# A change to a kernel

A Trainium2 kernel in raw Bass. Each change is traced through the code before it is run; then its result is given, and at the end why.

## The inputs

From the reference program:

~~~python
kernel_name = 'mk_adj_resnorm_d4_adj_r2_8c9fa1'
~~~

The reference program's inputs, by name, type and shape:

~~~text
x: float32 [16, 512, 256]
adj: int32 [16, 512, 512]
L0_gnn_w: float32 [256, 256]
L0_gnn_a1: float32 [256, 1]
L0_gnn_a2: float32 [256, 1]
L1_gnn_attn_w: float32 [3, 512]
L1_gnn_attn_b: float32 [3]
L1_gnn_W1: float32 [3, 256, 1024]
L1_gnn_b1: float32 [3, 1024]
L1_gnn_W2: float32 [3, 1024, 256]
L1_gnn_b2: float32 [3, 256]
L1_gnn_g1: float32 [3, 256]
L1_gnn_beta1: float32 [3, 256]
L1_gnn_g2: float32 [3, 256]
L1_gnn_beta2: float32 [3, 256]
L2_gnn_W: float32 [256, 256]
L2_gnn_a: float32 [512, 1]
L3_gnn_Wq: float32 [256, 256]
L3_gnn_Wk: float32 [256, 256]
L3_gnn_Wv: float32 [256, 256]
L3_gnn_Wo: float32 [256, 256]
~~~

## The kernel

This version passes the check below. Parts that the changes do not touch are left out, as marked.

~~~python
from contextlib import ExitStack
import concourse.bass as bass
from concourse import mybir
F32 = mybir.dt.float32
BF16 = mybir.dt.bfloat16
F32R = mybir.dt.float32r
I32 = mybir.dt.int32
ALU = mybir.AluOpType
ACT = mybir.ActivationFunctionType
P = 128
MASKED = 1e30
LOWEST = -3e38
# ... lines 13 to 16 left out
SLOTS = 2
class Batch:
    def __init__(self, it, ahead):
        self.it, self.ahead = it, ahead
# ... lines 21 to 26 left out
class Events:
    def __init__(self, sems, events, first=0):
        self.sems, self.first, self.places, total = sems, first, {}, 0
        for key, count in events:
# ... lines 31 to 33 left out
    def index(self, key, n=0):
        return self.places[key][n]
    def value(self, it, key, n=0):
        return it.times(self.per_batch, self.first + self.places[key][n] + 1)
def build(nc, x, adj, w0, a01, a02, attn_w, attn_b, w1, b1, w2, b2, g1, beta1, g2, beta2,
          w2g, a2g, wq, wk, wv, wo, out):
    B, N, D = x.shape
    L, _, F = w1.shape
    NT = N // P
    DC = D // P
    FC = F // P
    FQ = FC // 4
    HN = N // 2
    HT = NT // 2
    NH = 8
    DK = D // NH
    HPC = P // DK
    DA = D + 2
    PAIRS = B // SLOTS
    L1K = [f"L1.{l}" for l in range(L)]
    GRAPH = ["L0", "L2"]
    ATT = ["L0"] + L1K + ["L2"]
# ... lines 56 to 62 stand in the diff
        ("ending", "L1.2", "f103"), ("middle", "L0", "exp0 mx1"), ("ending", "L1.2", "f200"),
        ("middle", "L0", "exp1 pT0 pT1"), ("ending", "L1.2", "f110"), ("middle", "L0", "agg0"),
# ... lines 65 to 75 left out
        ("ending", "L2", "pT0 tk2 kp2 pT1"), ("middle", "L1.0", "f112"), ("ending", "L2", "agg0 tk3"),
        ("middle", "L1.0", "f203"), ("ending", "L2", "kp3 pT2 pT3 sum0"), ("middle", "L1.0", "f113"),
# ... lines 78 to 109 stand in the diff
    def half_batch(middle, other, after, ending=True, starting=True):
        place = {"middle": (middle, 0), "ending": (other, after), "starting": (other, after + 1)}
# ... lines 112 to 121 left out
    with ExitStack() as ctx:
        def sb(name, shape, dt=F32):
            return ctx.enter_context(nc.sbuf_tensor(name, shape, dt))
        def pair(name, shape, dt=F32):
            return [sb(f"{name}_{s}", shape, dt) for s in range(SLOTS)]
        def sem(name):
            return ctx.enter_context(nc.semaphore(name))
        def signal(name, events, first=0):
            return Events([sem(f"{name}_{s}") for s in range(SLOTS)], events, first)
# ... lines 131 to 149 left out
        wv_sb = sb("wv_sb", [P, DC, D])
        wo_sb = sb("wo_sb", [P, DC, D])
# ... lines 152 to 158 stand in the diff
        XT = pair("XT", [P, DC, N])
        V = pair("V", [P, NT, DA])
# ... lines 161 to 167 stand in the diff
        neg_max = pair("neg_max", [P, NT])
        head_min = pair("head_min", [P, NK])
        den = pair("den", [P, NT])
        rden = pair("rden", [P, NT])
# ... lines 172 to 180 left out
        def chunks(ap):
            return ap.rearrange("p a b -> p (a b)").rearrange("p (c n) -> p c n", c=DC)
        def rows_of(ap):
            return ap.rearrange("p a b -> p (a b)").rearrange("p (t n) -> p t n", n=N)
        q_sb = [chunks(R[s][:]) for s in range(SLOTS)]
        k_sb = [chunks(X[s][:]) for s in range(SLOTS)]
# ... lines 187 to 198 stand in the diff
                for s in range(SLOTS)]
        acc = [[ctx.enter_context(nc.psum_tensor(f"acc_{s}_{i}", [P, HT, D], F32)) for i in range(2)]
               for s in range(SLOTS)]
        def flat(bank):
            return bank[:].rearrange("p a b -> p (a b)")
        WEIGHTS = ["L0"] + L1K + ["L2"]
# ... lines 205 to 211 stand in the diff
        masked = signal("masked", [("L0", 3)])
        uses = [("xT L0", DC), ("v L0", NT), ("bc L0", 1), ("pT L0", NT)]
        for k in L1K:
            uses += [(f"xT0 {k}", DC), (f"xT1 {k}", DC), (f"s {k}", 1)] if k == L1K[0] else []
            uses += [(f"bc {k}", 1), (f"pT {k}", NT)]
# ... lines 217 to 224 stand in the diff
        filled = [[sem(f"filled_{s}_{i}") for i in range(2)] for s in range(SLOTS)]
# ... lines 226 to 241 stand in the diff
        summed = signal("summed", [(k, NT) for k in ATT])
        max_done = signal("max_done", [(k, NT) for k in ATT])
        neg_row_ready = signal("neg_row_ready", [("L2", NT)])
        edge_step = signal("edge_step", [("L0", 2)])
        topk_step = signal("topk_step", [("L2", 3 * NT)])
        lrelu_done = signal("lrelu_done", [(k, NT) for k in ATT])
# ... lines 248 to 254 stand in the diff
        elu_done = signal("elu_done", [(k, 2) for k in GRAPH])
        norms = [("L0", 2)] + [(k + c, 2) for k in L1K for c in (" h", " x")][:-1]
# ... lines 257 to 261 left out
        rstd_ready = signal("rstd_ready", norms)
        normed = signal("normed", norms)
# ... lines 264 to 270 stand in the diff
        class Use:
            def __init__(self, s, it, key, n=0):
                i = turn.index(key, n)
                self.bank = work[s][i % 2]
                self.filled, self.evacuated = filled[s][i % 2], evacuated[s][i % 2]
                self.turn = it.times(per_bank, i // 2 + 1)
        class HeadUse:
            def __init__(self, s, it, place, name):
                if place < 2:
                    self.bank = flat(acc[s][place])
                    self.filled, self.filled_at = acc_filled[place].sems[s], acc_filled[place].value(it, name)
                    self.evacuated, self.done = acc_evacuated[place].sems[s], acc_evacuated[place].value(it, name)
                    self.free = acc_evacuated[place].value(it, name) - 1
                else:
# ... lines 285 to 290 stand in the diff
            return range(half * HT, (half + 1) * HT)
        def half_rows(half):
# ... lines 293 to 314 left out
        def _(sp):
            n_loads = {k: 0 for k in WEIGHTS}
            def load(key, dst, src):
                sp.dma_start(dst, src).then_inc(loaded[key], 16)
# ... lines 319 to 323 left out
            def load_x(s, it):
                sp.dma_start(HX[s][:], x[it.times(SLOTS, s)].rearrange("(t p) d -> p t d", p=P)).then_inc(x_in.sems[s], 16)
            def row(src):
                return src.rearrange("(o d) one -> o (d one)", o=1)
            for s in range(SLOTS):
                sp.sem_inc(sent.sems[s], 32)
# ... lines 330 to 356 left out
                load("L2", dst[:], src.rearrange("(c p) n -> p c n", p=P))
            assert n_loads == N_LOADS
# ... lines 359 to 367 stand in the diff
                    hold(sp, "sync")
# ... lines 369 to 392 stand in the diff
                walk(it + 1, to_b, stages)
            walk(PAIRS - 1, closing, stages)
            for s in range(SLOTS):
                sp.wait_ge(sent.sems[s], sent.value(Batch(PAIRS - 1, 0), "L3", 2 * 16 - 1))
        @block.gpsimd
        def _(pool):
# ... lines 399 to 406 left out
            pool.memset(head_rows[:], 1.0).then_inc(consts, 1)
# ... lines 408 to 411 left out
            pool.affine_select(out=head_rows[:], in_=head_rows[:], compare_op=ALU.is_ge, fill=0.0, base=0,
                               pattern=[[1, P]], channel_multiplier=-DK).then_inc(consts, 1)
            pool.wait_ge(consts, N_CONSTS - 1)
            pool.affine_select(out=head_rows[:], in_=head_rows[:], compare_op=ALU.is_ge, fill=0.0, base=DK - 1,
                               pattern=[[-1, P]], channel_multiplier=DK).then_inc(consts, 1)
# ... lines 417 to 437 left out
                def stage(s, it, key):
                    rsqrt(s, it, key + " h" if key in L1K else key, half)
                return stage
            def h_affine(half):
                def stage(s, it, key):
                    if key in L1K:
                        affine(s, it, key + " h", half, R[s], g1_sb, c1_sb)
                return stage
            def after_xsum(half):
                def stage(s, it, key):
                    rsqrt(s, it, key + " x", half)
                return stage
            def after_x(half):
                def stage(s, it, key):
                    if key == L1K[-1]:
                        rsqrt(s, it, "L1", half)
# ... lines 454 to 467 left out
                        last.then_inc(x1_shifted.sems[s], 1)
                return stage
# ... lines 470 to 477 stand in the diff
                      "ysum0": after_sum(0), "ysum1": after_sum(1)}
            walk_opening(opening, stages, wait_weights)
# ... lines 480 to 484 left out
        def _(dve):
# ... lines 486 to 491 left out
            def wait_weights(key):
                dve.wait_ge(loaded[key], 16 * N_LOADS[key])
                hold(dve)
                if key == "L0":
                    fold_sources(w0_sb, [PT2[:, 0, half, 0:D] for half in range(2)], 0)
                    dve.wait_ge(folded[key], 2 * DC)
                    dve.tensor_scalar(w0_sb[:, :, D], w0_sb[:, :, D], -1.0, None, ALU.mult).then_inc(folded[key], 1)
                elif key == "L2":
                    fold_sources(wg_sb, [PT2[:, 0, 2 + half, :] for half in range(2)], DC)
                else:
                    l = L1K.index(key)
                    dve.tensor_tensor(c1_sb[:, l], c1_sb[:, l], PT2[:, 1, l, 0:D], ALU.add).then_inc(folded[key], 1)
                    bias = PT2[:, 1, 3, l:l + 1].broadcast_to([P, NT])
                    if l == 0:
                        dve.tensor_scalar(aw_sb[:, :, 0], aw_sb[:, :, 0], -1.0, None, ALU.mult).then_inc(folded[key], 1)
                        dve.memset(ab_sb[:, l], 0.0).then_inc(folded[key], 1)
                        dve.wait_ge(folded[key], 3)
                        dve.tensor_scalar(ab_sb[:, l, :, 0], bias, -1.0, None, ALU.mult).then_inc(folded[key], 1)
# ... lines 510 to 531 left out
                dve.wait_ge(adj_in.sems[s], adj_in.value(it, "L0", 15))
                dve.tensor_scalar(pos0[s][:], pos1[s][:], 0.0, MASKED, ALU.is_equal, ALU.mult).then_inc(masked.sems[s], 1)
                dve.wait_ge(masked.sems[s], masked.value(it, "L0", 0))
                dve.tensor_copy(pos1[s][:], pos0[s][:]).then_inc(masked.sems[s], 1)
                dve.wait_ge(masked.sems[s], masked.value(it, "L0", 1))
# ... lines 537 to 540 left out
                dve.wait_ge(masked.sems[s], masked.value(it, "L0", 2))
            def x_transposed(half):
                def stage(s, it, key):
                    cols = slice(0, N) if half is None else slice(half * HN, (half + 1) * HN)
                    u = Use(s, it, f"xT {key}" if half is None else f"xT{half} {key}", 1)
                    dve.wait_ge(u.filled, u.turn)
                    there, here = XT[s][:, 1, cols], u.bank[:, 0:cols.stop - cols.start]
                    dve.tensor_copy(there, here).then_inc(u.evacuated, 1)
# ... lines 549 to 587 left out
                                                 ALU.max if key == "L2" else ALU.min).then_inc(lrelu_done.sems[s], 1)
# ... lines 589 to 599 left out
                dve.wait_ge(edge_step.sems[s], edge_step.value(it, "L0", 0))
                dve.reciprocal(edge_nan[s][:], has_edge[s][:]).then_inc(edge_step.sems[s], 1)
                dve.wait_ge(edge_step.sems[s], edge_step.value(it, "L0", 1))
# ... lines 603 to 609 left out
                    dve.wait_ge(topk_step.sems[s], topk_step.value(it, "L2", 3 * t))
                    hold(dve)
                    dve.match_replace(left, top[s][:, t, 0:8], T[s][:, t, :], LOWEST).then_inc(topk_step.sems[s], 1)
                    dve.wait_ge(topk_step.sems[s], topk_step.value(it, "L2", 3 * t + 1))
# ... lines 614 to 617 left out
                def stage(s, it, key):
                    dve.wait_ge(topk_step.sems[s], topk_step.value(it, "L2", 3 * t + 2))
                    hold(dve)
                    dve.wait_ge(exp_done.sems[s], exp_done.value(it, key, t))
                    dve.scalar_tensor_tensor(T[s][:, t, :], T[s][:, t, :], top[s][:, t, TOPK - 1:TOPK],
                                             weight_tile(s, t), ALU.is_ge, ALU.mult).then_inc(kept.sems[s], 1)
# ... lines 624 to 680 left out
                def stage(s, it, key):
                    if key in L1K:
                        normalize(s, it, key + " h", half, HX[s])
                    else:
                        normalize(s, it, key, half, X[s] if key == "L3" else X1[s])
                return stage
            def h_transposed(half):
                def stage(s, it, key):
                    l = L1K.index(key)
                    u = Use(s, it, f"hT{half} {key}", 1)
                    dve.wait_ge(u.filled, u.turn)
                    dve.tensor_scalar(XT[s][:, 1, half * HN:(half + 1) * HN], u.bank[:, 0:HN], g1t_sb[:, l, 1:2],
                                      beta1t_sb[:, l, 1:2], ALU.mult, ALU.add).then_inc(u.evacuated, 1)
                return stage
            def after_ffn(half):
                def stage(s, it, key):
                    at = half_rows(half)
                    dve.wait_ge(affine_done.sems[s], affine_done.value(it, key + " h", half))
                    dve.wait_ge(acc_filled[half].sems[s], acc_filled[half].value(it, key + " ffn"))
                    dve.tensor_tensor(R[s][:, at, :], acc[s][half][:], R[s][:, at, :], ALU.add).then_inc(sum_ready.sems[s], 1)
                    statistics(s, it, key + " x", half)
                    dve.sem_inc(acc_evacuated[half].sems[s], 1)
# ... lines 703 to 713 left out
                    dve.wait_ge(x1_shifted.sems[s], x1_shifted.value(it, "L1"))
# ... lines 715 to 721 left out
            def keys(m):
                def stage(s, it, key):
                    u = Use(s, it, "k L3", m)
                    dve.wait_ge(u.filled, u.turn)
                    dve.tensor_copy(k_sb[s][:, m, :], u.bank[:]).then_inc(u.evacuated, 1)
                return stage
# ... lines 728 to 738 stand in the diff
                        use = HeadUse(s, it, r, f"scores {q}")
                        dve.tensor_tensor_reduce(score_tile(s, n), use.bank, pos0[s][:, half * HT + i, :], 1.0, HIGHEST,
# ... lines 741 to 778 stand in the diff
                    for t in tiles(half):
# ... lines 780 to 803 left out
        def _(act):
# ... lines 805 to 807 left out
            def x_transposed(half):
                def stage(s, it, key):
                    cols = slice(0, N) if half is None else slice(half * HN, (half + 1) * HN)
                    u = Use(s, it, f"xT {key}" if half is None else f"xT{half} {key}", 0)
                    act.wait_ge(u.filled, u.turn)
                    there, here = XT[s][:, 0, cols], u.bank[:, 0:cols.stop - cols.start]
                    act.activation(there, here, ACT.Copy).then_inc(u.evacuated, 1)
                return stage
            def projected(half):
                def stage(s, it, key):
                    for t in tiles(half):
                        u = Use(s, it, "v L0", t) if key == "L0" else Use(s, it, f"v{half} {key}", t % HT)
                        act.wait_ge(u.filled, u.turn)
                        w = D if key == "L3" else DA
                        act.activation(V[s][:, t, 0:w], u.bank[:, 0:w], ACT.Copy).then_inc(u.evacuated, 1)
# ... lines 823 to 838 left out
                        to = weight_tile(s, t) if key == "L2" else T[s][:, t, :]
# ... lines 840 to 845 left out
                def stage(s, it, key):
                    u = Use(s, it, f"pT {key}", t)
                    act.wait_ge(u.filled, u.turn)
                    act.activation(PT[s][:, :, t * P:(t + 1) * P], u.bank[:].rearrange("p (j n) -> p j n", j=NT), ACT.Copy)\
                        .then_inc(u.evacuated, 1)
# ... lines 851 to 863 left out
            def h_transposed(half):
                def stage(s, it, key):
                    l = L1K.index(key)
                    u = Use(s, it, f"hT{half} {key}", 0)
                    act.wait_ge(u.filled, u.turn)
                    act.activation(XT[s][:, 0, half * HN:(half + 1) * HN], u.bank[:, 0:HN], ACT.Identity,
                                   scale=g1t_sb[:, l, 0:1], bias=beta1t_sb[:, l, 0:1]).then_inc(u.evacuated, 1)
                return stage
            def gelu(half, quarter):
                def stage(s, it, key):
                    l = L1K.index(key)
                    for f in range(quarter * FQ, (quarter + 1) * FQ):
                        u = Use(s, it, f"g{half} {key}", f)
                        act.wait_ge(u.filled, u.turn)
                        act.activation(gT[s][:, f, :], u.bank[:, 0:HN], ACT.Gelu, bias=b1_sb[:, l, f:f + 1]).then_inc(u.evacuated, 1)
                return stage
            def queries(m):
                def stage(s, it, key):
                    u = Use(s, it, "q L3", m)
                    act.wait_ge(u.filled, u.turn)
                    act.activation(q_sb[s][:, m, :], u.bank[:], ACT.Copy, scale=-float(DK) ** -0.5).then_inc(u.evacuated, 1)
                return stage
            def head_exp(n):
                q, r = n // HPC, n % HPC
                m, half, i = QUADS[q]
                def stage(s, it, key):
                    use = HeadUse(s, it, r, f"scores {q}")
                    act.wait_ge(use.evacuated, use.done)
                    z = score_tile(s, n)
# ... lines 893 to 923 stand in the diff
            with act.Fori(0, PAIRS - 1) as it:
# ... lines 925 to 928 left out
        def _(pe):
# ... lines 930 to 936 left out
            def fill_in_ahead(s, it, use, stage, key):
                if (key, stage) in FILLERS:
                    u = Use(s, it, use, 0)
                    pe.wait_ge(u.evacuated, u.turn)
                    fill_in(u.bank, stage, key)
            def transpose_tiles(s, it, key, src, row_tiles):
                for c in range(DC):
                    u = Use(s, it, key, c)
                    pe.wait_ge(u.evacuated, u.turn)
                    for i, t in enumerate(row_tiles):
                        last = pe.transpose(u.bank[:, i * P:(i + 1) * P], src[:, t, c * P:(c + 1) * P], ident[:])
                    last.then_inc(u.filled, 1)
            def xT(half):
                def stage(s, it, key):
                    if key == "L0":
                        pe.wait_ge(x_in.sems[s], x_in.value(it, "L0", 15))
# ... lines 953 to 1032 left out
                def stage(s, it, key):
                    fill_in_ahead(s, it, f"hT{half} {key}", f"hT{half}", key)
                    pe.wait_ge(normed.sems[s], normed.value(it, key + " h", half))
                    transpose_tiles(s, it, f"hT{half} {key}", HX[s], tiles(half))
# ... lines 1037 to 1053 left out
            def ffn2(half, quarter):
                def stage(s, it, key):
# ... lines 1056 to 1058 left out
                    for f in range(quarter * FQ, (quarter + 1) * FQ):
                        u = Use(s, it, f"g{half} {key}", f)
                        pe.wait_ge(u.evacuated, u.turn + 1)
# ... lines 1062 to 1067 left out
            def project_transposed(m):
                def stage(s, it, key):
# ... lines 1070 to 1072 left out
                    for name, w in (("q", wq_sb), ("k", wk_sb)):
                        u = Use(s, it, f"{name} L3", m)
                        pe.wait_ge(u.evacuated, u.turn)
# ... lines 1076 to 1078 left out
                        last.then_inc(u.filled, 1)
                return stage
            def head_scores(q):
                m, half, i = QUADS[q]
                def stage(s, it, key):
                    if q % (NQ // DC) == 0:
                        for name in "qk":
                            use = Use(s, it, f"{name} L3", m)
                            pe.wait_ge(use.evacuated, use.turn + 1)
                    places = [HeadUse(s, it, r, f"scores {q}") for r in range(HPC)]
                    for use in places:
                        pe.wait_ge(use.evacuated, use.free)
                    t = half * HT + i
                    for r, use in enumerate(places):
                        rows = slice(r * DK, (r + 1) * DK)
# ... lines 1094 to 1113 stand in the diff
                    use = HeadUse(s, it, 1, "rdenT 0") if m == 0 else HeadUse(s, it, 2, "rden 1")
                    pe.wait_ge(rden_ready.sems[s], rden_ready.value(it, f"m{m}"))
                    pe.wait_ge(use.evacuated, use.free)
                    for t in range(NT):
                        last = pe.transpose(use.bank[0:HPC, t * P:(t + 1) * P], rden3[s][:, m, t, :], ident[:])
                    last.then_inc(use.filled, 1)
                return stage
            def rden_broadcast(m):
                def stage(s, it, key):
                    rows = HeadUse(s, it, 1, "rdenT 0") if m == 0 else HeadUse(s, it, 2, "rden 1")
# ... lines 1124 to 1130 stand in the diff
                    pe.wait_ge(acc_evacuated[half].sems[s], acc_evacuated[half].value(it, "L3") - 1)
                    for t in tiles(half):
                        for c in range(DC):
                            last = pe.matmul(acc[s][half][:, t % HT, :], XT[s][:, c, t * P:(t + 1) * P], wo_sb[:, c, :],
                                             start=(c == 0 and t % HT == 0), stop=(c == DC - 1), skip_group_check=True)
# ... lines 1136 to 1142 left out
                      "proj0": proj(0), "proj1": proj(1)}
            stages |= {f"pT{t}": weights_transposed(t) for t in range(NT)}
# ... lines 1145 to 1151 stand in the diff
                walk(it + 1, to_b, stages)
            walk(PAIRS - 1, closing, stages)
# ... lines 1154 to 1170 left out
~~~

## The check

Each version is built for the chip and then run in the instruction-level simulator with its race detector on. The run must end, and the outputs must be finite and agree with the reference within bounds. A version can fail by a data race, a semaphore race, a deadlock, NaN or inf, wrong values, a read of memory that it has not written, or a refusal by the build. The simulator fills memory that was never written with NaN and refuses most reads of bytes that still belong to an earlier tile. The race detector takes semaphore waits and drains, with what follows from them, as order. Queue order serves between TensorE's matmuls and transposes, except in the row-tile case below; on another engine it does not order a compute instruction's write after an earlier compute instruction's read, whatever the distance. It also counts as data races, when nothing orders them, two engines on one PSUM bank and 32-partition quadrant, reads included; two matmuls from different row tiles of one tiling mode into one bank and quadrant; and two Pool instructions in which different Q7 cores both read or both write the same 16 partitions, the cores being counted from each operand's start partition. A wait on an engine's compute instruction covers its earlier compute instructions. Most reads of SBUF or PSUM bytes last written under another tensor's name are refused, padding included.

## Change 1, to the kernel above

~~~diff
--- before.py
+++ after.py
@@ -56,7 +56,7 @@
     QUADS = [(m, half, i) for m in range(DC) for half in range(2) for i in range(HT)]
     NQ = len(QUADS)
     NK = HPC * NQ
-    GROUPS = 2 * DC
+    NB = N // DK
     HALF = [
         ("middle", "L0", "v1"), ("ending", "L1.2", "hT0 ha0 sum1 norm1 f100 f101 hT1"), ("middle", "L0", "bc zs0"),
         ("ending", "L1.2", "ha1"), ("middle", "L0", "mx0"), ("ending", "L1.2", "f102"), ("middle", "L0", "zs1"),
@@ -78,32 +78,31 @@
         ("ending", "L2", "norm0"), ("middle", "L1.0", "xsum0"), ("ending", "L2", "agg1"), ("ending", "L3", "xT0"),
         ("ending", "L2", "sum1"), ("middle", "L1.0", "xnorm0 f210 f211"), ("middle", "L1.1", "sx0"),
         ("middle", "L1.0", "xa0"), ("ending", "L3", "v0"), ("middle", "L1.0", "f212"), ("ending", "L2", "norm1"),
-        ("middle", "L1.0", "f213"), ("ending", "L3", "xT1"), ("middle", "L1.0", "xsum1"), ("ending", "L3", "load"),
-        ("middle", "L1.0", "xnorm1"), ("ending", "L3", "qk0"), ("middle", "L1.1", "sx1"), ("ending", "L3", "sq0"),
-        ("middle", "L1.0", "xa1"), ("middle", "L1.1", "bc zs0 mx0"), ("ending", "L3", "sr0"),
-        ("middle", "L1.1", "zs1 exp0 mx1"), ("ending", "L3", "v1"), ("middle", "L1.1", "exp1 pT0"),
-        ("ending", "L3", "qk1"), ("middle", "L1.1", "pT1"), ("ending", "L3", "ex0 ex1"), ("middle", "L1.1", "agg0"),
-        ("ending", "L3", "sq1 ex2 ex3 sr1 bt0 bt1 mv0 ex4 ex5"), ("middle", "L1.1", "pT2 pT3 sum0"),
-        ("ending", "L3", "sq2 sr2"), ("middle", "L1.1", "norm0 agg1"),
-        ("ending", "L3", "ex6 ex7 bt2 bt3 mv1 ex8 ex9"), ("middle", "L1.1", "hT0"), ("ending", "L3", "sq3"),
-        ("middle", "L1.1", "ha0"), ("ending", "L3", "sr3 ex10"), ("middle", "L1.1", "sum1 norm1 f100 f101 hT1 ha1"),
-        ("ending", "L3", "ex11"), ("middle", "L1.1", "f102 f103"), ("ending", "L3", "bt4"),
-        ("middle", "L1.1", "f200"), ("ending", "L3", "pv0 pc0 bt5 mv2 ex12"), ("middle", "L1.1", "f110"),
-        ("ending", "L3", "ex13 sq4 sr4"), ("middle", "L1.1", "f201"), ("ending", "L3", "rr0"),
-        ("middle", "L1.1", "f111"), ("ending", "L3", "ex14 ex15 bt6 bt7 mv3 ex16"), ("middle", "L1.1", "f202"),
-        ("ending", "L3", "ex17"), ("middle", "L1.1", "f112"), ("ending", "L3", "sq5 sr5"), ("middle", "L1.1", "f203"),
-        ("ending", "L3", "ex18 ex19 bt8 pv1 pc1"), ("middle", "L1.1", "f113 xsum0"), ("ending", "L3", "bt9"),
-        ("middle", "L1.1", "xnorm0 f210"), ("ending", "L3", "mv4 ex20 ex21 sq6 sr6"), ("middle", "L1.1", "f211"),
-        ("middle", "L1.2", "sx0"), ("middle", "L1.1", "xa0"), ("ending", "L3", "ex22"), ("middle", "L1.1", "f212"),
-        ("ending", "L3", "ex23 bt10 bt11 mv5 ex24 ex25 sq7 sr7"), ("middle", "L1.1", "f213"),
-        ("ending", "L3", "ex26"), ("middle", "L1.1", "xsum1"),
-        ("ending", "L3", "ex27 bt12 pv2 pc2 bt13 mv6 ex28 ex29"), ("middle", "L1.1", "xnorm1"),
-        ("ending", "L3", "ex30 ex31 rr1 bt14 bt15"), ("middle", "L1.2", "sx1"), ("ending", "L3", "mv7 rt0"),
-        ("middle", "L1.1", "xa1"), ("ending", "L3", "rb0 rt1 rb1"), ("middle", "L1.2", "bc"),
-        ("ending", "L3", "hn0 pv3"), ("middle", "L1.2", "zs0"), ("ending", "L3", "proj0 hn1"),
-        ("middle", "L1.2", "mx0 zs1 exp0 mx1"), ("ending", "L3", "ysum0"), ("middle", "L1.2", "exp1 pT0 pT1"),
-        ("ending", "L3", "norm0 proj1 ysum1"), ("middle", "L1.2", "agg0 pT2 pT3"),
-        ("ending", "L3", "norm1 store0 store1"), ("starting", "L0", "masks xT"),
+        ("middle", "L1.0", "f213"), ("ending", "L3", "xT1"), ("middle", "L1.0", "xsum1 xnorm1"),
+        ("ending", "L3", "qk0"), ("middle", "L1.1", "sx1"), ("ending", "L3", "sq0 sr0"), ("middle", "L1.0", "xa1"),
+        ("middle", "L1.1", "bc zs0 mx0"), ("ending", "L3", "v1"), ("middle", "L1.1", "zs1 exp0 mx1"),
+        ("ending", "L3", "rp0"), ("middle", "L1.1", "exp1 pT0 pT1"), ("ending", "L3", "qk1 ex0"),
+        ("middle", "L1.1", "agg0"), ("ending", "L3", "ex1 ex2 bt0 sq1 ex3 bt1 sr1 ex4"),
+        ("middle", "L1.1", "pT2 pT3 sum0"), ("ending", "L3", "ex5 ex6"), ("middle", "L1.1", "norm0 agg1"),
+        ("ending", "L3", "bt2 sq2 ex7 bt3 sr2 ex8"), ("middle", "L1.1", "hT0"), ("ending", "L3", "ex9"),
+        ("middle", "L1.1", "ha0"), ("ending", "L3", "ex10"), ("middle", "L1.1", "sum1 norm1 f100"),
+        ("ending", "L3", "bt4"), ("middle", "L1.1", "f101 hT1 ha1"), ("ending", "L3", "sq3"),
+        ("middle", "L1.1", "f102 f103"), ("ending", "L3", "ex11"), ("middle", "L1.1", "f200"),
+        ("ending", "L3", "bt5 sr3 ex12 ex13"), ("middle", "L1.1", "f110"), ("ending", "L3", "ex14 bt6 sq4"),
+        ("middle", "L1.1", "f201 f111"), ("ending", "L3", "ex15 bt7 pv0 rp1 sr4 pc0"), ("middle", "L1.1", "f202"),
+        ("ending", "L3", "ex16"), ("middle", "L1.1", "f112"), ("ending", "L3", "ex17 ex18"),
+        ("middle", "L1.1", "f203"), ("ending", "L3", "bt8 sq5 ex19 bt9"), ("middle", "L1.1", "f113"),
+        ("ending", "L3", "sr5"), ("middle", "L1.1", "xsum0"), ("ending", "L3", "ex20"),
+        ("middle", "L1.1", "xnorm0 f210"), ("ending", "L3", "ex21 ex22 bt10 sq6"), ("middle", "L1.1", "f211"),
+        ("middle", "L1.2", "sx0"), ("middle", "L1.1", "xa0"), ("ending", "L3", "ex23"), ("middle", "L1.1", "f212"),
+        ("ending", "L3", "bt11 sr6 ex24 ex25 ex26 bt12 sq7"), ("middle", "L1.1", "f213"), ("ending", "L3", "ex27"),
+        ("middle", "L1.1", "xsum1"), ("ending", "L3", "bt13 sr7 ex28 ex29 ex30 bt14 ex31"),
+        ("middle", "L1.1", "xnorm1"), ("ending", "L3", "bt15 rr0 rr1 rt0 rt1"), ("middle", "L1.2", "sx1"),
+        ("ending", "L3", "rb0"), ("middle", "L1.1", "xa1"), ("ending", "L3", "hn0 rb1 pv1"), ("middle", "L1.2", "bc"),
+        ("ending", "L3", "load hn1"), ("middle", "L1.2", "zs0"), ("ending", "L3", "proj0"),
+        ("middle", "L1.2", "mx0 zs1 exp0 mx1"), ("ending", "L3", "ysum0"), ("middle", "L1.2", "exp1"),
+        ("ending", "L3", "norm0"), ("middle", "L1.2", "pT0 pT1"), ("ending", "L3", "proj1 ysum1"),
+        ("middle", "L1.2", "agg0 pT2 pT3"), ("ending", "L3", "norm1 store0 store1"), ("starting", "L0", "masks xT"),
         ("middle", "L1.2", "sum0 norm0 agg1"), ("starting", "L0", "v0"),
     ]
     FILLERS = {("L3", "v1"): 12}
@@ -152,7 +151,8 @@
         head_rows = sb("head_rows", [HPC, P])
         PT2 = sb("PT2", [P, HPC, NT, HN])
         gT = pair("gT", [P, FC, HN])
-        HX = pair("HX", [P, NT, D])
+        HP = pair("HP", [P, 2 * NT * D])
+        HX = [HP[s][:, 0:NT * D].rearrange("p (t d) -> p t d", d=D) for s in range(SLOTS)]
         X = pair("X", [P, NT, D])
         X1 = pair("X1", [P, NT, D])
         R = pair("R", [P, NT, D])
@@ -161,7 +161,7 @@
         T = pair("T", [P, NT, N])
         PT = pair("PT", [P, NT, N])
         pos0 = pair("pos0", [P, NT, N], BF16)
-        pos1 = pair("pos1", [P, NT, N], BF16)
+        pos1 = [HP[s][:, NT * D:2 * NT * D].bitcast(BF16).rearrange("p (t n) -> p t n", n=N) for s in range(SLOTS)]
         s12 = pair("s12", [P, NT, 2])
         row_max = pair("row_max", [P, NT])
         neg_row = pair("neg_row", [P, NT])
@@ -187,12 +187,13 @@
         def row_sums(s):
             return top[s][:].rearrange("p t k -> p (t k)")[:, 0:2 * NT].rearrange("p (t k) -> p t k", k=2)
         def score_tile(s, n):
-            place = n % (2 * NT)
-            return (T[s] if place < NT else PT[s])[:, place % NT, :]
-        def turned_tile(s, r):
-            return gT[s][:].rearrange("p f n -> p (f n)")[:, r * N:(r + 1) * N]
-        def moved_rows(r):
-            return PT2[:, r].rearrange("p a b -> p (a b)")
+            return T[s][:, n % HPC, :]
+        def turned_tiles(s, r):
+            if r < 2:
+                return PT2[:].rearrange("p r a b -> p (r a b)").rearrange("p (r t n) -> p r t n", r=2, t=NT)[:, r]
+            return gT[s][:].rearrange("p f n -> p (f n)").rearrange("p (t n) -> p t n", n=N) if r == 2 else PT[s]
+        def values_of_blocks(s):
+            return HP[s][:].rearrange("p (t g d) -> p t g d", t=NT, g=HPC)
         def weight_tile(s, t):
             return rows_of((HX[s] if t < HT else X[s])[:])[:, t % HT, :]
         work = [[ctx.enter_context(nc.psum_tensor(f"work_{s}_{i}", [P, N], F32)) for i in range(2)]
@@ -205,7 +206,7 @@
         loaded = {k: sem(f"loaded_{k.replace('.', '_')}") for k in WEIGHTS}
         folded = {k: sem(f"folded_{k.replace('.', '_')}") for k in WEIGHTS}
         consts = sem("consts")
-        held = {engine: sem(f"held_{engine}") for engine in ("vector", "sync", "gpsimd")}
+        held = {engine: sem(f"held_{engine}") for engine in ("vector", "sync", "gpsimd", "tensor")}
         x_in = signal("x_in", [("L0", 16)])
         adj_in = signal("adj_in", [("L0", 16)])
         sent = signal("sent", [("L3", 2 * 16)], first=32)
@@ -217,8 +218,10 @@
             uses += [(f"hT0 {k}", DC), (f"g0 {k}", 2 * FQ), (f"hT1 {k}", DC), (f"g0 {k}", FC - 2 * FQ), (f"g1 {k}", FC)]
         uses += [("xT0 L2", DC), ("v0 L2", HT), ("xT1 L2", DC), ("v1 L2", HT), ("bc L2", 1), ("pT L2", NT)]
         uses += [("xT0 L3", DC), ("v0 L3", HT), ("xT1 L3", DC), ("q L3", 1), ("k L3", 1), ("scores 0", 2), ("v1 L3", HT), ("q L3", 1), ("k L3", 1)]
-        uses += [(f"scores {q}", 2) for q in range(1, NQ)]
-        uses += [("rden 1", 2)]
+        for q in range(1, NQ):
+            uses += [(f"outputs {q // (NQ // DC) - 1}", 2)] if q % (NQ // DC) == 1 and q > 1 else []
+            uses += [(f"scores {q}", 2)]
+        uses += [("rden 1", 2), (f"outputs {DC - 1}", 2)]
         turn = Events(None, uses)
         assert turn.per_batch % 2 == 0
         per_bank = turn.per_batch // 2
@@ -226,16 +229,11 @@
         evacuated = [[sem(f"evacuated_{s}_{i}") for i in range(2)] for s in range(SLOTS)]
         acc_uses = [(k, 1) for k in ["L0"] + [k + c for k in L1K for c in ("", " ffn")] + ["L2"]] + [("scores 0", 1)]
         acc_uses = [list(acc_uses) for h in range(2)]
-        for q in range(NQ):
-            if q + 1 < NQ:
-                for h in range(2):
-                    acc_uses[h] += [(f"scores {q + 1}", 1)]
-            if q % 2 == 0 and q:
-                acc_uses[0] += [(f"outputs {q // 2 - 1}", 1)]
-            if q + 1 == NQ:
-                acc_uses[1] += [("rdenT 0", 1)]
-        acc_uses[0] += [("rden 0", 1), ("L3", 1)]
-        acc_uses[1] += [(f"outputs {GROUPS - 1}", 1), ("L3", 1)]
+        for h in range(2):
+            for q in range(1, NQ):
+                acc_uses[h] += [(f"outputs {q // (NQ // DC) - 1}", 1)] if q % (NQ // DC) == 1 and q > 1 else []
+                acc_uses[h] += [(f"scores {q}", 1)]
+            acc_uses[h] += [("rdenT 0" if h else "rden 0", 1), (f"outputs {DC - 1}", 1), ("L3", 1)]
         acc_filled = [signal(f"acc_filled{h}", acc_uses[h]) for h in range(2)]
         acc_evacuated = [signal(f"acc_evacuated{h}", acc_uses[h], first=1) for h in range(2)]
         neg_max_ready = signal("neg_max_ready", [(k, NT) for k in ATT])
@@ -248,7 +246,7 @@
         row_summed = signal("row_summed", [(k, 2 * NT) for k in L1K[1:]])
         scored = signal("scored", [(k, 2) for k in L1K[1:]])
         exp_done = signal("exp_done", [(k, NT) for k in ATT] + [("heads", NK)])
-        moved = signal("moved", [(f"q{q}", 16 * HPC * HPC) for q in range(NQ)])
+        spread = signal("spread", [(f"m{m}", 16 * HPC * HPC) for m in range(DC)])
         turned = signal("turned", [("heads", NK)])
         kept = signal("kept", [("L2", NT)])
         rden_ready = signal("rden_ready", [(k, 2) for k in ATT] + [("m0", 1), ("m1", 1)])
@@ -264,7 +262,6 @@
         affines = [(k + c, 2) for k in L1K for c in (" h", " x")][:-1]
         affine_half = signal("affine_half", affines)
         affine_done = signal("affine_done", affines)
-        first_normed = signal("first_normed", [("L3", 1)])
         x1_shifted = signal("x1_shifted", [("L1", 1)])
         def hold(eng, name="vector"):
             eng.sem_inc(held[name], 1)
@@ -285,6 +282,8 @@
                     u = Use(s, it, name, place - 2)
                     self.bank, self.filled, self.filled_at = u.bank[:], u.filled, u.turn
                     self.evacuated, self.free, self.done = u.evacuated, u.turn, u.turn + 1
+        def rden_rows(s, m):
+            return (q_sb if m == 0 else k_sb)[s][0:HPC, 0, :]
         def target_score(s, key, t):
             return s12[s][:, t, 0:1] if key in L1K else V[s][:, t, D:D + 1]
         def tiles(half):
@@ -359,9 +358,28 @@
             def load_next(s, it, key):
                 if it.is_number(PAIRS - 1):
                     return
-                sp.wait_ge(kept.sems[s], kept.value(it, "L2", NT - 1))
-                hold(sp, "sync")
+                for place in range(HPC):
+                    use = HeadUse(s, it, place, f"outputs {DC - 1}")
+                    sp.wait_ge(use.filled, use.filled_at)
+                    hold(sp, "sync")
                 load_x(s, it.next())
+            def spread_values(m):
+                def stage(s, it, key):
+                    if m == 0:
+                        for t in tiles(1):
+                            use = Use(s, it, "v1 L3", t % HT)
+                            sp.wait_ge(use.evacuated, use.turn + 1)
+                            hold(sp, "sync")
+                    else:
+                        for place in range(HPC):
+                            use = HeadUse(s, it, place, f"outputs {m - 1}")
+                            sp.wait_ge(use.filled, use.filled_at)
+                            hold(sp, "sync")
+                    for g in range(HPC):
+                        for a in range(HPC):
+                            sp.dma_start(values_of_blocks(s)[a * DK:(a + 1) * DK, :, g, :],
+                                         V[s][g * DK:(g + 1) * DK, :, m * P:(m + 1) * P]).then_inc(spread.sems[s], 16)
+                return stage
             def store(half):
                 def stage(s, it, key):
                     sp.wait_ge(normed.sems[s], normed.value(it, "L3", half))
@@ -369,24 +387,7 @@
                     there = out[it.times(SLOTS, s)].rearrange("(t p) d -> p t d", p=P)
                     sp.dma_start(there[:, half_rows(half), :], X[s][:, half_rows(half), :]).then_inc(sent.sems[s], 16)
                 return stage
-            def move_blocks(q):
-                m, half, i = QUADS[q]
-                def stage(s, it, key):
-                    sp.wait_ge(turned.sems[s], turned.value(it, "heads", HPC * (q + 1) - 1))
-                    hold(sp, "sync")
-                    if q % 2 == 0 and q:
-                        outputs = HeadUse(s, it, 0, f"outputs {q // 2 - 1}")
-                        sp.wait_ge(outputs.filled, outputs.filled_at)
-                        hold(sp, "sync")
-                    here = gT[s][:].rearrange("p f n -> p (f n)").rearrange("p (r g n) -> p r g n", r=HPC, g=HPC)
-                    there = PT2[:].rearrange("p r a b -> p r (a b)").rearrange("p r (i a n) -> p r i a n", i=HT, a=HPC)
-                    for a in range(HPC):
-                        for g in range(HPC):
-                            sp.dma_start(there[g * DK:(g + 1) * DK, :, i, a, :], here[a * DK:(a + 1) * DK, :, g, :])\
-                                .then_inc(moved.sems[s], 16)
-                return stage
-            stages = {"load": load_next, "store0": store(0), "store1": store(1)}
-            stages |= {f"mv{q}": move_blocks(q) for q in range(NQ)}
+            stages = {"load": load_next, "store0": store(0), "store1": store(1)} | {f"rp{m}": spread_values(m) for m in range(DC)}
             walk(0, opening, stages)
             with sp.Fori(0, PAIRS - 1) as it:
                 walk(it, to_a, stages)
@@ -470,8 +471,10 @@
             def load_next(s, it, key):
                 if it.is_number(PAIRS - 1):
                     return
-                pool.wait_ge(max_done.sems[s], max_done.value(it, L1K[-1], NT - 1))
-                hold(pool, "gpsimd")
+                for place in range(HPC):
+                    use = HeadUse(s, it, place, f"outputs {DC - 1}")
+                    pool.wait_ge(use.filled, use.filled_at)
+                    hold(pool, "gpsimd")
                 load_adj(s, it.next())
             stages = {"load": load_next, "sum0": after_sum(0), "sum1": after_sum(1), "ha0": h_affine(0), "ha1": h_affine(1),
                       "xsum0": after_xsum(0), "xsum1": after_xsum(1), "xnorm0": after_x(0), "xnorm1": after_x(1), "xa0": x_affine(0), "xa1": x_affine(1),
@@ -728,11 +731,12 @@
             def head_scores(q, part):
                 m, half, i = QUADS[q]
                 def stage(s, it, key):
+                    if q:
+                        dve.wait_ge(turned.sems[s], turned.value(it, "heads", HPC * (q - 1) + 2 * part + 1))
                     if part == 0:
                         last = HeadUse(s, it, HPC - 1, f"scores {q}")
-                        if q > 1:
-                            dve.wait_ge(turned.sems[s], turned.value(it, "heads", HPC * (q - 1) - 1))
                         dve.wait_ge(last.filled, last.filled_at)
+                    if q or part == 0:
                         hold(dve)
                     for r in range(2 * part, 2 * part + 2):
                         n = HPC * q + r
@@ -741,38 +745,38 @@
                                                  ALU.add, ALU.min, head_min[s][:, n:n + 1]).then_inc(use.evacuated, 1)
                 return stage
             def blocks_turned(q, part):
-                def stage(s, it, key):
-                    if q and part == 0:
-                        dve.wait_ge(moved.sems[s], moved.value(it, f"q{q - 1}", 16 * HPC * HPC - 1))
-                        hold(dve)
+                m, half, i = QUADS[q]
+                def stage(s, it, key):
+                    if m and half * HT + i == 0 and part == 0:
+                        for place in range(HPC):
+                            use = HeadUse(s, it, place, f"outputs {m - 1}")
+                            dve.wait_ge(use.filled, use.filled_at)
                     for r in range(2 * part, 2 * part + 2):
                         n = HPC * q + r
                         dve.wait_ge(exp_done.sems[s], exp_done.value(it, "heads", n))
-                        dve.transpose(turned_tile(s, r), score_tile(s, n).rearrange("p (t g j) -> p g t j", t=NT, g=HPC))\
-                            .then_inc(turned.sems[s], 1)
+                        dve.transpose(turned_tiles(s, r)[:, half * HT + i, :], score_tile(s, n)).then_inc(turned.sems[s], 1)
                 return stage
             def heads_reciprocal(m):
                 def stage(s, it, key):
                     dve.wait_ge(exp_done.sems[s], exp_done.value(it, "heads", (m + 1) * NK // DC - 1))
                     dve.reciprocal(rden3[s][:, m], den3[s][:, m]).then_inc(rden_ready.sems[s], 1)
                 return stage
+            def blocks_of(ap, a):
+                return ap.rearrange("p (t g j) -> p t g j", t=NT, g=HPC)[:, :, a, :]
             def heads_normed(s, it, key):
-                last = HeadUse(s, it, 3, "rden 1")
-                dve.wait_ge(last.filled, last.filled_at)
-                outputs = HeadUse(s, it, 0, f"outputs {GROUPS - 2}")
+                outputs = HeadUse(s, it, HPC - 1, "outputs 0")
                 dve.wait_ge(outputs.evacuated, outputs.done)
-                dve.tensor_tensor(XT[s][:, 1, 0:HN], XT[s][:, 1, 0:HN], last.bank[:, 0:HN], ALU.mult)\
-                    .then_inc(first_normed.sems[s], 1)
                 use = HeadUse(s, it, 0, "rden 0")
                 dve.wait_ge(use.filled, use.filled_at)
                 dve.tensor_tensor(XT[s][:, 0, :], XT[s][:, 0, :], use.bank, ALU.mult).then_inc(use.evacuated, 1)
             def last_normed(s, it, key):
-                use = HeadUse(s, it, 1, f"outputs {GROUPS - 1}")
-                dve.wait_ge(use.filled, use.filled_at)
                 last = HeadUse(s, it, 3, "rden 1")
                 dve.wait_ge(last.evacuated, last.done)
-                dve.scalar_tensor_tensor(XT[s][:, 1, HN:N], use.bank[:, 0:HN], 0.0, chunks(R[s][:])[:, 1, HN:N],
-                                         ALU.max, ALU.mult).then_inc(use.evacuated, 1)
+                for a in range(HPC):
+                    use = HeadUse(s, it, a, f"outputs {DC - 1}")
+                    dve.wait_ge(use.filled, use.filled_at)
+                    dve.scalar_tensor_tensor(blocks_of(XT[s][:, 1, :], a), use.bank[:, 0:P].rearrange("p (t j) -> p t j", t=NT), 0.0,
+                                             blocks_of(chunks(R[s][:])[:, 1, :], a), ALU.max, ALU.mult).then_inc(use.evacuated, 1)
             def after_proj(half):
                 def stage(s, it, key):
                     dve.wait_ge(acc_filled[half].sems[s], acc_filled[half].value(it, "L3"))
@@ -893,31 +897,29 @@
                     act.activation(z, z, ACT.Exp, bias=head_min[s][:, n:n + 1], scale=-1.0,
                                    accum_out=den3[s][:, m, half * HT + i, r:r + 1]).then_inc(exp_done.sems[s], 1)
                 return stage
-            def group_outputs(g):
-                m, half = g // 2, g % 2
-                def stage(s, it, key):
-                    use = HeadUse(s, it, 0, f"outputs {g}")
+            def outputs_copied(s, it, key):
+                for a in range(HPC):
+                    use = HeadUse(s, it, a, "outputs 0")
                     act.wait_ge(use.filled, use.filled_at)
-                    act.activation(XT[s][:, m, half * HN:(half + 1) * HN], use.bank[:, 0:HN], ACT.Relu).then_inc(use.evacuated, 1)
-                return stage
+                    act.activation(XT[s][:, 0, :].rearrange("p (t g j) -> p t g j", t=NT, g=HPC)[:, :, a, :],
+                                   use.bank[:, 0:P].rearrange("p (t j) -> p t j", t=NT), ACT.Relu).then_inc(use.evacuated, 1)
             def rden_transposed(m):
                 def stage(s, it, key):
                     use = HeadUse(s, it, 1, "rdenT 0") if m == 0 else HeadUse(s, it, 2, "rden 1")
-                    act.wait_ge(turned.sems[s], turned.value(it, "heads", HPC * (NQ - 1) - 1))
                     act.wait_ge(use.filled, use.filled_at)
-                    act.activation(T[s][0:HPC, m, :], use.bank[0:HPC, :], ACT.Copy).then_inc(use.evacuated, 1)
+                    act.activation(rden_rows(s, m), use.bank[0:HPC, :], ACT.Copy).then_inc(use.evacuated, 1)
                 return stage
             def rden_broadcast(s, it, key):
                 use = HeadUse(s, it, 3, "rden 1")
-                act.wait_ge(first_normed.sems[s], first_normed.value(it, "L3"))
-                act.activation(chunks(R[s][:])[:, 1, HN:N], use.bank[:, HN:N], ACT.Copy).then_inc(use.evacuated, 1)
+                act.wait_ge(use.filled, use.filled_at)
+                act.activation(chunks(R[s][:])[:, 1, :], use.bank, ACT.Copy).then_inc(use.evacuated, 1)
             stages = {"xT": x_transposed(None), "xT0": x_transposed(0), "xT1": x_transposed(1),
                       "v0": projected(0), "v1": projected(1), "zs0": sums(0), "zs1": sums(1),
                       "exp0": exp(0), "exp1": exp(1), "pT0": weights_transposed(0), "pT2": weights_transposed(2),
                       "agg0": elu_parts(0), "agg1": elu_parts(1), "hT0": h_transposed(0), "hT1": h_transposed(1),
                       "qk0": queries(0), "qk1": queries(1),
                       "rt0": rden_transposed(0), "rt1": rden_transposed(1), "rb1": rden_broadcast}
-            stages |= {f"pc{g}": group_outputs(g) for g in range(GROUPS - 1)}
+            stages |= {"pc0": outputs_copied}
             stages |= {f"f1{h}{q}": gelu(h, q) for h in range(2) for q in range(4)}
             stages |= {f"ex{n}": head_exp(n) for n in range(NK)}
             walk_opening(opening, stages, wait_weights)
@@ -1094,20 +1096,24 @@
                         pe.matmul(use.bank, q_sb[s][rows, m, t * P:(t + 1) * P], k_sb[s][rows, m, :],
                                   start=True, stop=True).then_inc(use.filled, 1)
                 return stage
-            def group_outputs(g):
-                m = g // 2
-                place = 0 if g + 1 < GROUPS else 1
-                def stage(s, it, key):
-                    pe.wait_ge(moved.sems[s], moved.value(it, f"q{2 * g + 1}", 16 * HPC * HPC - 1))
-                    use = HeadUse(s, it, place, f"outputs {g}")
-                    pe.wait_ge(use.evacuated, use.free)
-                    for j in range(NT):
-                        for r in range(HPC):
-                            h = m * HPC + r
-                            last = pe.matmul(use.bank[r * DK:(r + 1) * DK, 0:HN], V[s][:, j, h * DK:(h + 1) * DK],
-                                             moved_rows(r).rearrange("p (x t i) -> p t x i", t=NT, i=DK)[:, j],
-                                             start=(j == 0), stop=(j == NT - 1), skip_group_check=True)
-                    last.then_inc(use.filled, 1)
+            def head_outputs(m):
+                def stage(s, it, key):
+                    pe.wait_ge(spread.sems[s], spread.value(it, f"m{m}", 16 * HPC * HPC - 1))
+                    pe.wait_ge(turned.sems[s], turned.value(it, "heads", (m + 1) * NK // DC - 1))
+                    places = [HeadUse(s, it, a, f"outputs {m}") for a in range(HPC)]
+                    for use in places:
+                        pe.wait_ge(use.evacuated, use.free)
+                    hold(pe, "tensor")
+                    for b in range(NB):
+                        for a, use in enumerate(places):
+                            rows = slice(a * DK, (a + 1) * DK)
+                            for r in range(HPC):
+                                last = pe.matmul(use.bank[r * DK:(r + 1) * DK, 0:P],
+                                                 values_of_blocks(s)[rows, b // HPC, b % HPC, r * DK:(r + 1) * DK],
+                                                 turned_tiles(s, r)[rows, :, b * DK:(b + 1) * DK],
+                                                 start=(b == 0), stop=(b == NB - 1), skip_group_check=True)
+                            if b == NB - 1:
+                                last.then_inc(use.filled, 1)
                 return stage
             def rden_transposed(m):
                 def stage(s, it, key):
@@ -1124,7 +1130,7 @@
                     pe.wait_ge(rows.evacuated, rows.done)
                     use = HeadUse(s, it, 0, "rden 0") if m == 0 else HeadUse(s, it, 3, "rden 1")
                     pe.wait_ge(use.evacuated, use.free)
-                    pe.matmul(use.bank, head_rows[:], T[s][0:HPC, m, :], start=True, stop=True).then_inc(use.filled, 1)
+                    pe.matmul(use.bank, head_rows[:], rden_rows(s, m), start=True, stop=True).then_inc(use.filled, 1)
                 return stage
             def proj(half):
                 def stage(s, it, key):
@@ -1145,7 +1151,7 @@
             stages |= {f"f1{h}{q}": ffn1(h, q) for h in range(2) for q in range(4)}
             stages |= {f"f2{h}{q}": ffn2(h, q) for h in range(2) for q in range(4)}
             stages |= {f"sq{q}": head_scores(q) for q in range(NQ)}
-            stages |= {f"pv{g}": group_outputs(g) for g in range(GROUPS)}
+            stages |= {f"pv{m}": head_outputs(m) for m in range(DC)}
             walk_opening(opening, stages, wait_weights)
             with pe.Fori(0, PAIRS - 1) as it:
                 walk(it, to_a, stages)
~~~

### Trace

1. Hunks in order.
   - `NB = N // DK` replaces `GROUPS`.
   - HALF reorders the L3 stages: `rp0`/`rp1` replace `mv*`, `pv0`/`pv1` replace four `pv`, and `load` moves after `pv1`.
   - `HP` merges `HX` and `pos1`.
   - `score_tile`, `turned_tiles` and `values_of_blocks` remap T, PT2, gT, PT and HP.
   - `held` gains "tensor".
   - The work and acc use lists get `outputs 0/1` on all four places.
   - `moved` becomes `spread`, and `first_normed` goes.
   - `rden_rows` uses R and X rows.
   - SP gets `spread_values`, and both loads wait on `outputs 1`.
   - DVE `head_scores`, `blocks_turned`, `heads_normed` and `last_normed` change.
   - ACT `outputs_copied`, `rden_transposed` and `rden_broadcast` change.
   - PE `head_outputs` and `rden_broadcast` change.

2. Sizes. `XT[:, 0..1]` and `PT2` viewed as two [4, 512] tiles give D=256, DC=2, N=512, NT=4, HN=256, DK=32, HPC=4, NQ=8, NK=32 and NB=16. PT2 holds 4·4·256 = 4096 = 2·2048 elements. gT must be 2048, so FC=8. HP is 2048 fp32 (8192 bytes); HX and pos1 took 4096 each before, so the space is equal. The bitcast half gives 2048 bf16 = NT·N.

3. Use order. For q=5, `q % 4 == 1 and q > 1` inserts `outputs 0` before `scores 5`. HALF has `sq4 ... pv0 ... sq5`, which agrees. At the end PE issues `rt0 rt1 rb0 rb1 pv1`. acc 0 has `rden 0, outputs 1, L3`, acc 1 has `rdenT 0, outputs 1, L3`, and work has `rden 1` (2), `outputs 1` (2). These match. Work uses grow by 4, so parity is kept.

4. Do score tiles get overwritten too soon? T[:, r] for q=1 part 0 waits on turned index 4·0+1 = 1, incremented by `bt0`, which stands before `sq1`. Part 1 waits on index 3, from `bt1` before `sr1`. For q=7, `bt12` precedes `sq7` and `bt13` precedes `sr7`. That covers the reads by the transposes. q=0 waits on PE's `last.filled`, which covers the L2 transposes of T.

5. Turned tiles. `bt8` (q=4, part 0) waits on `outputs 0` filled on all four places before rewriting tile 0. Later bt stages follow it on DVE after that wait. PE waits for turned index 15 or 31 before reading. PT2 is shared by both slots, but the other slot's first `bt0` comes on DVE after `hn1`, which waits on all four `outputs 1`. No overlap remains.

6. Spread. Each `rp` issues 16 DMAs of +16 = 256, equal to `16 * HPC * HPC`. PE waits for the whole 256. `rp1` is issued only after `outputs 0` is filled, and PE filled that after waiting for the first 256, so increments cannot mix. The source V is covered by the evacuation wait of `v1 L3`. HX and pos1 readers of the L1 and L2 phases lie behind the chain L2 sum, norm, xT, v. Source and destination are both [32, 4, 128], with partitions stepped by dim 0 only, as DMA needs.

7. Arithmetic. The block transpose gives turned[32a+j, t, 32b+i] = weight of query 128t+32a+i, key 32b+j. `values_of_blocks[32a+j, b//4, b%4, :]` is V of key 32b+j. Bank a collects queries of block a for all t, in columns (t, i), and the copies place them at `[:, :, a, :]`. The values are right.

8. PSUM rules for `head_outputs`. Row tile a writes only bank a; r picks the quadrant. `start=(b == 0)` clears one bank × quadrant, which the Trainium skill's PSUM page gives as the zero region on trn2, so the four groups of a bank do not disturb each other. Two row tiles never share a bank here.

9. rden rows. R[0:4] chunk 0 and X[0:4] chunk 0 replace T. ACT waits `use.filled`, issued by PE after `sq7`, so q and k reads are done. PE waits `rows.evacuated`. ACT's `rb1` writes R chunk 1, disjoint from chunk 0. Clean.

10. `pv1` places: place 0 is freed by DVE `hn0`, place 1 by ACT `rt0`, place 2 by `rt1`, place 3 by `rb1`. All stand before `pv1` in HALF. The loads on SP and Pool wait on `outputs 1` filled; neither is needed by `pv1`. No cycle is visible.

11. Who orders `proj0` after XT chunk 1? New `last_normed` writes it in four instructions, a=0..3, each with output `blocks_of(XT[s][:, 1, :], a)`, i.e. columns 128t+32a..128t+32a+31 for every t. Each increments its own place's semaphore: a=0 increments `acc_evacuated[0]`, a=1 `acc_evacuated[1]`, a=2 and a=3 the work banks' `evacuated`.

12. The reader: `proj(0)` waits on `acc_evacuated[0].value(it, "L3") - 1`, the count after acc 0's previous use, now `outputs 1` with a=0. Then it reads `XT[s][:, c, t*P:(t+1)*P]` for t=0,1 and c=0,1. With c=1, t=0 that is columns 0..127 of chunk 1, of which only 0..31 come from a=0. Columns 32..127 come from a=1..3, issued after the awaited instruction. The wait line follows `def stage` directly, with no omitted line between.

13. Could another PE wait cover a=3? Between `pv1` and `proj0`, HALF has `bc`, `load hn1` and `zs0`. `bc` stands before `hn1`, so a DVE event it waits for would be earlier. `zs0` is an ACT stage in the printed table; a PE part is not shown, and `last_normed`'s work-bank increments go to this slot's semaphores, not the middle slot's. Chunk 0 is covered, since `hn0` precedes a=0 on DVE. Before the change, `rden 0`'s evacuation followed the first-half writes, with the second half only needed by `proj1`; the block layout broke that split.

14. `proj1` waits on acc 1, the a=1 instruction, so by itself it misses a=2 and a=3 too. It stands after `ysum0` and `norm0`, whose DVE work may cover it through unseen lines. It does not alter the finding.

15. Weighing: tile remaps, counts, PSUM rules and loads close. The unordered pair is DVE's writes of XT chunk 1 for a=1..3 against PE's `proj0` reads. It occurs in each slot's L3 on every schedule, since no printed semaphore links them. A race detector should report it before any wrong value is compared. Forecast: a data race.

Verdict before the run: it fails with a data race (chance of passing: 6 in 100).

### Result

The version failed with a data race.

~~~text
RaceCondition: Single-core race (core 0)
READ(XT_0) without proper synchronization with prior op WRITE(XT_0) which is DVE instruction #684, but this READ is only synchronized with DVE instructions through #683.
Prior Instruction I-2525 : DVE TensorScalarPtr wait:S[acc_filled1_0]>=R[DVE_tmp_1891] out=[dt.float32@XT_0_set+544:[[1024, 128], [128, 4], [1, 32]]] in=[dt.float32@acc_0_1_set:[[512, 128], [1, 128]], 0, dt.float32@R_0_set+544:[[1024, 128], [128, 4], [1, 32]]] op0=AluOpType.max reverse0=False op1=AluOpType.mult reverse1=False apply_transpose=False is_tensor_scalar_addr=False is_scalar_tensor_tensor=True is_tensor_tensor_scan=False negate_second_output=False  update:S[acc_evacuated1_0]++1
Current Instruction I-8903 :  PE Matmult out=[dt.float32@acc_0_0_set:[[512, 128], [1, 256]]] in=[dt.float32@wo_sb_set+256:[[512, 128], [1, 256]], dt.float32@XT_0_set+512:[[1024, 128], [1, 128]]] start_tensor_calc=False stop_tensor_calc=True tile_size=(128, 128) tile_position=(0, 0) 
~~~

## Trying a fix

Steps 11 and 12 found it: DVE #684 is the `a=1` write at `XT_0_set+544`; PE's `I-8903`, `proj0` with `c=1`, is ordered only through #683, `a=0`. Both `proj` halves must await `a=3`, whose wait covers the earlier DVE writes.

~~~diff
--- before.py
+++ after.py
@@ -1136,4 +1136,6 @@
                 def stage(s, it, key):
                     pe.wait_ge(acc_evacuated[half].sems[s], acc_evacuated[half].value(it, "L3") - 1)
+                    last_outputs = HeadUse(s, it, HPC - 1, f"outputs {DC - 1}")
+                    pe.wait_ge(last_outputs.evacuated, last_outputs.done)
                     for t in tiles(half):
                         for c in range(DC):
~~~

The new wait takes the increment of the last of the four DVE writes, so chunk 1 is complete before either projection reads it. `hn1` precedes `proj0`, so no cycle appears. The awaited use is the bank's last of the batch, and later increments need a PE fill that follows the wait. The counts do not change. The remaining risk is a hidden race in the many remapped buffers, some of whose readers stand in left-out lines. Chance of passing: 80 in 100.

The patched version passed the check.

The pass confirms that waiting for the fourth write closes the reported race; the patched version was not run on a chip. It cures the fault and gives up nothing of the change. "Both `proj` halves must await `a=3`" is too strong: `proj1` follows `proj0` in PE's queue, so the second wait is redundant. Reversing the loop in `last_normed`, so that `a=0` comes last, should also serve; no run tested it.

## Why change 1 failed

The deciding rule is in the Trainium skill's architecture overview: engines run in parallel and are ordered only through semaphores. Before the change, `rden 0`'s evacuation on acc 0 followed the first-half writes of both chunks, and the second half was read only by `proj(1)`. On a chip the matmul could read columns not yet written, so harm is possible; not run.

The trace in hindsight. The forecast was right, and steps 11 and 12 decided it.

Step 13 left open whether an unshown PE part of `zs0` waits for a later DVE event; the message settles that for this pair. Step 14's doubt about `proj1` rested on left-out lines, and the message does not settle it for the failing version. In the patched version the wait in `proj0` comes earlier in PE's queue and covers `proj1` as well. The closures in steps 3 to 10 agree with the pass of the patched version, which adds only this wait.

To carry over. When one compute write that released a reader is split into several that each increment a different semaphore, compare the columns the reader takes with those written by the compute instruction it still waits for and by that engine's earlier compute instructions, which the wait also covers. Here a block-wise split of XT left `proj(0)` waiting for the first of four writes.
